# A change to a kernel

A Trainium2 kernel in Tile. Each change is traced through the code before it is run; then its result is given, and at the end why.

## The inputs

From the reference program:

~~~python
kernel_name = 'mk_recurrent_d1_jaxref_r4_6f8e87'
~~~

The reference program's inputs, by name, type and shape:

~~~text
L0_attn_x: float32 [4, 512, 512]
L0_attn_w_qkv: float32 [512, 1536]
L0_attn_w_out: float32 [512, 512]
L0_attn_q_gamma: float32 [32]
L0_attn_k_gamma: float32 [32]
L0_ffn_wq_gate: int32 [1408, 512]
L0_ffn_s_gate: float32 [1408]
L0_ffn_wq_up: int32 [1408, 512]
L0_ffn_s_up: float32 [1408]
L0_ffn_wq_down: int32 [512, 1408]
L0_ffn_s_down: float32 [512]
~~~

## The kernel

This version passes the check below. Parts that the changes do not touch are left out, as marked.

~~~python
from contextlib import ExitStack
import numpy as np
import concourse.bass as bass
import concourse.tile as tile
from concourse import mybir
from concourse.bass import ts
from concourse.masks import make_identity
from concourse._compat import with_exitstack
F32 = mybir.dt.float32
F32R = mybir.dt.float32r
U32 = mybir.dt.uint32
I32 = mybir.dt.int32
AF = mybir.ActivationFunctionType
ALU = mybir.AluOpType
AX = mybir.AxisListType
PSUM = bass.MemoryType.PSUM
P = 128
B, N, D = 4, 512, 512
NH, HD = 16, 32
HID = 1408
NT = N // P
NC = D // P
NF = HID // P
HPG = P // HD
LN_EPS = 1e-5
RMS_EPS = 1e-6
THETA = 10000.0
ZERO_POINT = 128.0
BIG = 1e30
EXACT_MAX = 4096.0
def rope_table():
    exponent = np.arange(0, HD, 2, dtype=np.float32) / np.float32(HD)
    inv_freq = np.float32(1.0) / np.float32(THETA) ** exponent
    freqs = np.arange(N, dtype=np.float32)[:, None] * inv_freq[None, :]
    emb = np.concatenate((freqs, freqs), axis=-1)
    sign = np.where(np.arange(HD) < HD // 2, -1.0, 1.0).astype(np.float32)
    k = np.stack((np.cos(emb), np.sin(emb) * sign), axis=1)
    q = k * np.float32(-1.0 / np.sqrt(HD))
    return np.ascontiguousarray(np.stack((q, k), axis=1).astype(np.float32))
@with_exitstack
def interleaved(
    ctx: ExitStack,
    tc: tile.TileContext,
    x: bass.AP,
    w_qkv: bass.AP,
    w_out: bass.AP,
    q_gamma: bass.AP,
    k_gamma: bass.AP,
    wq_gate: bass.AP,
    s_gate: bass.AP,
    wq_up: bass.AP,
    s_up: bass.AP,
    wq_down: bass.AP,
    s_down: bass.AP,
    rope: bass.AP,
    out: bass.AP,
    wide: bass.AP,
):
    nc = tc.nc
    xf = x.rearrange("b t d -> (b t) d")
# ... lines 61 to 70 stand in the diff
    ps_v = ctx.enter_context(tc.tile_pool(name="ps_v", bufs=1, space=PSUM))
    ps_d = ctx.enter_context(tc.tile_pool(name="ps_d", bufs=1, space=PSUM))
    ctx.enter_context(tc.manual_schedule())
    def work(name):
        return wk.tile([P, N], F32, tag="wk", name=name)
    def bank_a(name):
        return ps_a.tile([P, 512], F32, tag="a", name=name)
    def bank_t(name):
# ... lines 79 to 84 stand in the diff
            xt = xp.tile([P, D], F32, tag="x", name=f"x_{b}_{t}")
            nc.sync.dma_start(xt, xf[ts(b * NT + t, P), :])
# ... lines 87 to 98 stand in the diff
        nc.scalar.dma_start(gam[:, i, 1, half:HD], g[0:half].partition_broadcast(P))
    tab = const.tile([P, NT, 2, 2, HD], F32, name="tab")
    nc.scalar.dma_start(tab, rope.rearrange("(t p) a c d -> p t a c d", p=P))
    srow = work("srow")
    at = 0
    for s in (s_gate, s_up):
        n = s.shape[0] // P
        nc.scalar.dma_start(srow[at : at + n, 0:P], s.rearrange("(c p) -> c p", p=P))
# ... lines 107 to 116 stand in the diff
        out=mask,
        in_=mask,
        compare_op=ALU.is_ge,
        fill=BIG,
        base=N - P,
        pattern=[[-1, N]],
        channel_multiplier=1,
    )
    wout = const.tile([P, NC, D], F32, name="wout")
    wgT = const.tile([P, NC, HID], F32R, name="wgT")
    wuT = const.tile([P, NC, HID], F32R, name="wuT")
    wdT = const.tile([P, NF, D], F32R, name="wdT")
    scales = const.tile([P, 2 * NF], F32, name="scales")
    def prepare_scales():
        tp = bank_t("sps")
        nc.tensor.transpose(tp[:, 0:at], srow[0:at, 0:P], ident[0:at, 0:at])
        nc.vector.tensor_copy(scales, tp[:, 0:at])
    def prepare_table():
        tab_f = tab.rearrange("p t a c d -> p t (a c d)")
        gam_f = gam.rearrange("p a c d -> p (a c d)")
        nc.vector.tensor_tensor(
# ... lines 138 to 193 stand in the diff
        nc.vector.tensor_reduce(row, largest, AX.X, ALU.max)
        tp = bank_t("largest_t")
# ... lines 196 to 208 stand in the diff
            st = small.tile([P, nc.vector.BN_STATS_DIM], F32, tag="st", name=f"st_{b}_{t}")
# ... lines 210 to 225 stand in the diff
        tp3 = tp.rearrange("p (c r) -> p c r", r=P)
# ... lines 227 to 299 stand in the diff
                bank = bank_a(f"sc_{self.id}_{j}")
# ... lines 301 to 308 stand in the diff
                self.banks.append(bank)
# ... lines 310 to 323 stand in the diff
                    accum_out=least,
                )
                nc.scalar.activation(
                    pr,
                    pr,
                    AF.Exp,
                    bias=least,
                    scale=-1.0,
                    accum_out=self.sums[:, self.t, j : j + 1],
                )
                self.probs.append(pr)
        def turn(self, n, scalar):
            tp = bank_t(f"pt_{self.id}_{n}")
            pT = ptp.tile([P, N], F32, tag="pT", name=f"pT_{self.id}_{n}")
            for i in range(self.per):
                for k in range(self.t + 1):
                    nc.tensor.transpose(
                        tp[:, ts(i * (self.t + 1) + k, P)],
                        self.probs[n * self.per + i][:, ts(k, P)],
# ... lines 343 to 365 stand in the diff
                    )
        def spread_sums(self):
            nc.vector.reciprocal(self.sums, self.sums)
            self.spread = work(f"spread_{self.id}")
            nc.gpsimd.tensor_copy(
                heads(self.spread),
                self.sums.rearrange("p t j -> p (t j)")
                .unsqueeze(2)
                .to_broadcast([P, NT * HPG, HD]),
            )
        def divide(self):
            tp = bank_t(f"rt_{self.id}")
            for t in range(NT):
# ... lines 379 to 389 stand in the diff
            bank = bank_a(f"h{i}_{b}_{f}")
            for c in range(NC):
                for a in (xh, xl):
                    nc.tensor.matmul(
                        bank,
                        lhsT=w[:, c, ts(f, P)],
                        rhs=a[:, c, :],
                        start=(c == 0 and a is xh),
                        stop=(c == NC - 1 and a is xl),
# ... lines 399 to 412 stand in the diff
            for a in range(2):
                nc.tensor.matmul(
                    bank,
                    lhsT=h[:, i, a, ts(t, P)],
                    rhs=wdT[:, f, :],
                    start=(i == 0 and a == 0),
                    stop=(f == fs[-1] and a == 1),
                )
        def add():
            at = acc[:, t, :]
            if g == 0:
                nc.vector.tensor_copy(at, bank)
            else:
                nc.vector.tensor_tensor(at, bank, at, ALU.add)
            if g == NC - 1:
                nc.gpsimd.tensor_tensor(at, at, sdown, ALU.mult)
        return add
    def gate_all(b):
        for t in range(NT):
            nc.scalar.activation(acc[:, t, :], acc[:, t, :], AF.Silu)
    def project_out(b, t):
        xr = xp.tile([P, D], F32, tag="x", name=f"xr_{b}_{t}")
        nc.sync.dma_start(xr, xf[ts(b * NT + t, P), :])
        bank = bank_a(f"so_{b}_{t}")
# ... lines 437 to 443 stand in the diff
            )
        o = work(f"o_{b}_{t}")
# ... lines 446 to 575 stand in the diff
    last.divide()
    for t in range(NT):
        project_out(B - 1, t)
@with_exitstack
def in_float32(
    ctx: ExitStack,
    tc: tile.TileContext,
    x: bass.AP,
    w_qkv: bass.AP,
    w_out: bass.AP,
    q_gamma: bass.AP,
    k_gamma: bass.AP,
    wq_gate: bass.AP,
    s_gate: bass.AP,
    wq_up: bass.AP,
    s_up: bass.AP,
    wq_down: bass.AP,
    s_down: bass.AP,
    rope: bass.AP,
    out: bass.AP,
):
    nc = tc.nc
    xf = x.rearrange("b t d -> (b t) d")
    of = out.rearrange("b t d -> (b t) d")
    const = ctx.enter_context(tc.tile_pool(name="const", bufs=1))
    xp = ctx.enter_context(tc.tile_pool(name="xp", bufs=2 * NT))
    xtp = ctx.enter_context(tc.tile_pool(name="xtp", bufs=1))
    seq = ctx.enter_context(tc.tile_pool(name="seq", bufs=4))
    pp = ctx.enter_context(tc.tile_pool(name="pp", bufs=6))
    ptp = ctx.enter_context(tc.tile_pool(name="ptp", bufs=6))
    wk = ctx.enter_context(tc.tile_pool(name="wk", bufs=8))
    small = ctx.enter_context(tc.tile_pool(name="small", bufs=4))
    ps_acc = ctx.enter_context(tc.tile_pool(name="ps_acc", bufs=4, space=PSUM))
    ps_mm = ctx.enter_context(tc.tile_pool(name="ps_mm", bufs=3, space=PSUM))
    ps_pv = ctx.enter_context(tc.tile_pool(name="ps_pv", bufs=1, space=PSUM))
    def work(name, dtype=F32):
        return wk.tile([P, N], dtype, tag="wk", name=name)
# ... lines 613 to 617 left out
    def evacuate(dst, src):
        copies[0] += 1
        if copies[0] % 2:
            nc.vector.tensor_copy(dst, src)
        else:
            nc.scalar.copy(dst, src)
    def load_x(b):
        tiles = []
        for t in range(NT):
            xt = xp.tile([P, D], F32, tag="x", name=f"x_{b}_{t}")
            nc.sync.dma_start(xt, xf[ts(b * NT + t, P), :])
            tiles.append(xt)
        return tiles
    ident = const.tile([P, P], F32, name="ident")
    make_identity(nc, ident)
    x_next = load_x(0)
    wqkv = const.tile([P, NC, 3 * D], F32, name="wqkv")
    for c in range(NC):
        nc.sync.dma_start(wqkv[:, c, :], w_qkv[ts(c, P), :])
    mask = const.tile([P, N], F32, name="mask")
    nc.gpsimd.memset(mask, 0.0)
    nc.gpsimd.affine_select(
# ... lines 640 to 643 left out
        base=N - P,
        pattern=[[-1, N]],
        channel_multiplier=1,
    )
    gam = const.tile([P, 2, 2, HD], F32, name="gam")
    half = HD // 2
    for i, g in enumerate((q_gamma, k_gamma)):
        nc.sync.dma_start(gam[:, i, 0, :], g.partition_broadcast(P))
        nc.sync.dma_start(gam[:, i, 1, 0:half], g[half:HD].partition_broadcast(P))
        nc.sync.dma_start(gam[:, i, 1, half:HD], g[0:half].partition_broadcast(P))
    tab = const.tile([P, NT, 2, 2, HD], F32, name="tab")
    nc.sync.dma_start(tab, rope.rearrange("(t p) a c d -> p t a c d", p=P))
    tab_f = tab.rearrange("p t a c d -> p t (a c d)")
    gam_f = gam.rearrange("p a c d -> p (a c d)")
    nc.vector.tensor_tensor(
        tab_f, tab_f, gam_f.unsqueeze(1).to_broadcast([P, NT, 4 * HD]), ALU.mult
    )
    wout = const.tile([P, NC, D], F32, name="wout")
    nc.sync.dma_start(wout, w_out.rearrange("(c p) m -> p c m", p=P))
    scales = const.tile([P, 2 * NF + NC], F32, name="scales")
    srow = work("srow")
    at = 0
    for s in (s_gate, s_up, s_down):
        n = s.shape[0] // P
# ... lines 668 to 670 left out
    nc.tensor.transpose(sps[:, 0:at], srow[0:at, 0:P], ident[0:at, 0:at])
    nc.vector.tensor_copy(scales, sps[:, 0:at])
    wgT = const.tile([P, NC, HID], F32, name="wgT")
    wuT = const.tile([P, NC, HID], F32, name="wuT")
    wdT = const.tile([P, NF, D], F32, name="wdT")
    def prepare(src, scale, n, dst, name):
        raw = work(f"raw_{name}", I32)
        nc.sync.dma_start(raw[:, : n * P], src)
        wf = work(f"wf_{name}")
        nc.vector.tensor_scalar(
            wf[:, : n * P], raw[:, : n * P], -ZERO_POINT, scale, ALU.add, ALU.mult
        )
        tp = mm_bank(f"wt_{name}")
        for c in range(n):
            nc.tensor.transpose(tp[:, ts(c, P)], wf[:, ts(c, P)], ident)
        tp3 = tp[:, : n * P].rearrange("p (c r) -> p c r", r=P)
        evacuate(dst, tp3)
    def preparations():
        for i, (src, dst) in enumerate(((wq_gate, wgT), (wq_up, wuT))):
            for f in range(NF):
                col = i * NF + f
                yield (src[ts(f, P), :], scales[:, col : col + 1], NC, dst[:, :, ts(f, P)], f"{i}_{f}")
        for m in range(NC):
            for f in range(0, NF, 4):
                n = min(4, NF - f)
                col = 2 * NF + m
                yield (
                    wq_down[ts(m, P), f * P : (f + n) * P],
                    scales[:, col : col + 1],
                    n,
                    wdT[:, f : f + n, ts(m, P)],
                    f"2_{m}_{f}",
                )
    todo = list(preparations())
    def normalise(b, x_tiles):
        xnT = xtp.tile([P, NC, N], F32, tag="xnT", name=f"xnT_{b}")
        mv = small.tile([P, NT, 2], F32, tag="mv", name=f"mv_{b}")
        for t in range(NT):
            st = small.tile([P, nc.vector.BN_STATS_DIM], F32, tag="st", name=f"st_{b}_{t}")
            nc.vector.bn_stats(st, x_tiles[t])
            nc.vector.bn_aggr(mv[:, t, :], st)
        rstd = small.tile([P, NT], F32, tag="ln_rstd", name=f"ln_rstd_{b}")
        nc.vector.tensor_scalar_add(rstd, mv[:, :, 1], LN_EPS)
        nc.scalar.sqrt(rstd, rstd)
        nc.vector.reciprocal(rstd, rstd)
        for t in range(NT):
            xn = work(f"xn_{b}_{t}")
            nc.vector.tensor_scalar(
                xn, x_tiles[t], mv[:, t, 0:1], rstd[:, t : t + 1], ALU.subtract, ALU.mult
            )
            tp = mm_bank(f"xnt_{b}_{t}")
            for c in range(NC):
                nc.tensor.transpose(tp[:, ts(c, P)], xn[:, ts(c, P)], ident)
            tp3 = tp.rearrange("p (c r) -> p c r", r=P)
            evacuate(xnT[:, :, ts(t, P)], tp3)
        return xnT
    def project_qkv(b, xnT):
        qT = seq.tile([P, NC, N], F32, tag="seq", name=f"qT_{b}")
        kT = seq.tile([P, NC, N], F32, tag="seq", name=f"kT_{b}")
        v = seq.tile([P, NT, D], F32, tag="seq", name=f"v_{b}")
        def rotated(t):
            banks = []
            for i in range(3):
                bank = acc_bank(f"qk_{b}_{t}_{i}") if i < 2 else mm_bank(f"v_{b}_{t}")
                for c in range(NC):
                    nc.tensor.matmul(
                        bank,
# ... lines 738 to 744 left out
            ss = small.tile([P, 2, NH], F32, tag="ss", name=f"ss_{b}_{t}")
            for i in range(2):
                sq = work(f"sq_{b}_{t}_{i}")
# ... lines 748 to 754 left out
            res = []
            for i in range(2):
# ... lines 757 to 764 left out
                qc = work(f"qc_{b}_{t}_{i}")
                qc3 = qc.rearrange("p (h d) -> p h d", d=HD)
                cos = tab[:, t, i, 0, :].unsqueeze(1).to_broadcast([P, NH, HD])
                nc.gpsimd.tensor_tensor(qc3, qn3, cos, ALU.mult)
                qs = work(f"qs_{b}_{t}_{i}")
                qs3 = qs.rearrange("p (h d) -> p h d", d=HD)
                for lo, hi in ((0, half), (half, 0)):
                    sin = tab[:, t, i, 1, lo : lo + half].unsqueeze(1)
# ... lines 773 to 781 left out
        def turn(t, pair):
            for i, dst in enumerate((qT, kT)):
                tp = mm_bank(f"qkt_{b}_{t}_{i}")
                for g in range(NC):
                    nc.tensor.transpose(tp[:, ts(g, P)], pair[i][:, ts(g, P)], ident)
                evacuate(dst[:, :, ts(t, P)], tp.rearrange("p (g r) -> p g r", r=P))
        before = None
        for t in range(NT):
            pair = rotated(t)
            if before is not None:
                turn(*before)
            before = (t, pair)
        turn(*before)
        return qT, kT, v
    def attention(b, qT, kT, v, between):
        oT = seq.tile([P, NC, N], F32, tag="seq", name=f"oT_{b}")
        sums, pvs = {}, {}
        def scores(g, t):
            if t == 0:
                sums[g] = small.tile([P, NT, HPG], F32, tag="sums", name=f"sums_{b}_{g}")
            keys = (t + 1) * P
            banks = []
            for j in range(HPG):
                bank = acc_bank(f"sc_{b}_{g}_{t}_{j}")
                rows = slice(j * HD, (j + 1) * HD)
                nc.tensor.matmul(
                    bank[:, :keys],
                    lhsT=qT[rows, g, ts(t, P)],
                    rhs=kT[rows, g, :keys],
                    start=True,
                    stop=True,
                )
                banks.append(bank)
            least = small.tile([P, HPG], F32, tag="least", name=f"least_{b}_{g}_{t}")
            probs = []
            for j in range(HPG):
                pr = pp.tile([P, N], F32, tag="pr", name=f"pr_{b}_{g}_{t}_{j}")
                nc.vector.tensor_tensor_reduce(
                    out=pr[:, :keys],
                    in0=banks[j][:, :keys],
                    in1=mask[:, N - keys :],
                    scale=1.0,
                    scalar=3.0e38,
                    op0=ALU.add,
                    op1=ALU.min,
                    accum_out=least[:, j : j + 1],
                )
                nc.scalar.activation(
                    pr[:, :keys],
                    pr[:, :keys],
                    AF.Exp,
                    bias=least[:, j : j + 1],
                    scale=-1.0,
                    accum_out=sums[g][:, t, j : j + 1],
                )
                probs.append(pr)
            return probs
        def values(g, t, probs):
            if t == 0:
                pvs[g] = ps_pv.tile([P, N], F32, tag="pv", name=f"pv_{b}_{g}")
            keys = (t + 1) * P
            turned = []
            for j in range(HPG):
                tp = mm_bank(f"pt_{b}_{g}_{t}_{j}")
                for k in range(t + 1):
                    nc.tensor.transpose(tp[:, ts(k, P)], probs[j][:, ts(k, P)], ident)
                pT = ptp.tile([P, N], F32, tag="pT", name=f"pT_{b}_{g}_{t}_{j}")
                evacuate(pT[:, :keys], tp[:, :keys])
                turned.append(pT)
            for k in range(t + 1):
                for j in range(HPG):
                    head = g * HPG + j
                    nc.tensor.matmul(
                        pvs[g][j * HD : (j + 1) * HD, ts(t, P)],
                        lhsT=v[:, k, ts(head, HD)],
                        rhs=turned[j][:, ts(k, P)],
                        start=(k == 0),
                        stop=(k == t),
                    )
            if t == NT - 1:
                finish(g)
# ... lines 863 to 875 left out
        before = None
# ... lines 877 to 885 left out
    def project_out(b, oT):
        s = seq.tile([P, NT, D], F32, tag="seq", name=f"s_{b}")
        for t in range(NT):
            bank = mm_bank(f"so_{b}_{t}")
            for g in range(NC):
                nc.tensor.matmul(
                    bank,
                    lhsT=oT[:, g, ts(t, P)],
                    rhs=wout[:, g, :],
                    start=(g == 0),
                    stop=(g == NC - 1),
                )
            evacuate(s[:, t, :], bank)
        return s
    def ffn(b, xnT, s, x_tiles):
        down = [acc_bank(f"dn_{b}_{t}") for t in range(NT)]
# ... lines 902 to 918 left out
        def contract(f, h):
            for t in range(NT):
                nc.tensor.matmul(
                    down[t],
                    lhsT=h[:, ts(t, P)],
                    rhs=wdT[:, f, :],
                    start=(f == 0),
                    stop=(f == NF - 1),
                )
        before = None
# ... lines 929 to 941 left out
        x_tiles = x_next
        xnT = normalise(b, x_tiles)
        qT, kT, v = project_qkv(b, xnT)
# ... lines 945 to 950 left out
        oT = attention(b, qT, kT, v, between)
        s = project_out(b, oT)
        ffn(b, xnT, s, x_tiles)
def attn_times_ffn(tc: tile.TileContext, *args: bass.AP):
    nc = tc.nc
    with tc.tile_pool(name="flag", bufs=1) as flag:
# ... lines 957 to 974 left out
def kernel(**inputs):
# ... lines 976 to 981 left out
    for name, a in given.items():
        arrays[f"in_{name}"] = a
        args.append(
            nc.dram_tensor(f"in_{name}", a.shape, mybir.dt.from_np(a.dtype), kind="ExternalInput").ap()
        )
    args.append(nc.dram_tensor("out_0", (B, N, D), F32, kind="ExternalOutput").ap())
# ... lines 988 to 991 left out
~~~

## The check

Each version is built for the chip and then run in the instruction-level simulator with its race detector on. The run must end, and the outputs must be finite and agree with the reference within bounds. A version can fail by a data race, a semaphore race, a deadlock, NaN or inf, wrong values, a read of memory that it has not written, or a refusal by the build. The simulator fills memory that was never written with NaN and refuses most reads of bytes that still belong to an earlier tile. Tile gives a tile its slot at its first write; tiles of one tag take their slots in the order in which the code first writes them, while other ready work may be reordered; a deadlock over slots is found when the kernel is built.

## Change 1, to the kernel above

~~~diff
--- before.py
+++ after.py
@@ -61,10 +61,13 @@
     of = out.rearrange("b t d -> (b t) d")
     const = ctx.enter_context(tc.tile_pool(name="const", bufs=1))
     seq = ctx.enter_context(tc.tile_pool(name="seq", bufs=1))
-    xp = ctx.enter_context(tc.tile_pool(name="xp", bufs=NT + 1))
+    two = ctx.enter_context(tc.tile_pool(name="two", bufs=2))
+    xp = ctx.enter_context(tc.tile_pool(name="xp", bufs=NT))
     pp = ctx.enter_context(tc.tile_pool(name="pp", bufs=6))
     ptp = ctx.enter_context(tc.tile_pool(name="ptp", bufs=4))
-    wk = ctx.enter_context(tc.tile_pool(name="wk", bufs=5))
+    qp = ctx.enter_context(tc.tile_pool(name="qp", bufs=NT))
+    tp_ = ctx.enter_context(tc.tile_pool(name="tmp", bufs=3))
+    wk = ctx.enter_context(tc.tile_pool(name="wk", bufs=3))
     small = ctx.enter_context(tc.tile_pool(name="small", bufs=4))
     ps_a = ctx.enter_context(tc.tile_pool(name="ps_a", bufs=4, space=PSUM))
     ps_t = ctx.enter_context(tc.tile_pool(name="ps_t", bufs=2, space=PSUM))
@@ -79,6 +82,11 @@
         return ps_t.tile([P, 512], F32, tag="t", name=name)
     def heads(a):
         return a.rearrange("p (h d) -> p h d", d=HD)
+    def copy(scalar, dst, src):
+        if scalar:
+            nc.scalar.copy(dst, src)
+        else:
+            nc.vector.tensor_copy(dst, src)
     def load_x(b):
         tiles = []
         for t in range(NT):
@@ -87,12 +95,13 @@
             tiles.append(xt)
         return tiles
     half = HD // 2
-    chunks = [list(range(3 * g, min(3 * g + 3, NF))) for g in range(NC)]
-    FC = len(chunks[0])
+    first = NF - 3 * (NC - 1)
+    chunks = [list(range(first))] + [list(range(first + 3 * g, first + 3 * g + 3)) for g in range(NC - 1)]
+    FC = 3
     ident = const.tile([P, P], F32, name="ident")
     make_identity(nc, ident)
     x_tiles = [load_x(0)] + [None] * (B - 1)
-    gam = const.tile([P, 2, 2, HD], F32, name="gam")
+    gam = work("gam")[:, 0 : 4 * HD].rearrange("p (a c d) -> p a c d", a=2, c=2)
     for i, g in enumerate((q_gamma, k_gamma)):
         nc.scalar.dma_start(gam[:, i, 0, :], g.partition_broadcast(P))
         nc.scalar.dma_start(gam[:, i, 1, 0:half], g[half:HD].partition_broadcast(P))
@@ -107,10 +116,14 @@
         at += n
     sdown = const.tile([P, D], F32, name="sdown")
     nc.scalar.dma_start(sdown, s_down.partition_broadcast(P))
-    wqkv = const.tile([P, NC, 3 * D], F32, name="wqkv")
-    for i in range(3):
+    wqkv = const.tile([P, NC, 3, NC, P], F32, name="wqkv")
+    def load_wqkv(groups):
         for c in range(NC):
-            nc.sync.dma_start(wqkv[:, c, ts(i, D)], w_qkv[ts(c, P), ts(i, D)])
+            nc.sync.dma_start(
+                wqkv[:, c, :, groups, :],
+                w_qkv[ts(c, P), :].rearrange("p (i g d) -> p i g d", i=3, g=NC)[:, :, groups, :],
+            )
+    load_wqkv(slice(0, 1))
     mask = const.tile([P, N], F32, name="mask")
     nc.gpsimd.memset(mask, 0.0)
     nc.gpsimd.affine_select(
@@ -138,56 +151,60 @@
             tab_f, tab_f, gam_f.unsqueeze(1).to_broadcast([P, NT, 4 * HD]), ALU.mult
         )
     def preparations():
-        for f in range(NF):
-            for name, src, dst in (("g", wq_gate, wgT), ("u", wq_up, wuT)):
-                yield src[ts(f, P), :], NC, dst[:, :, ts(f, P)], f"{name}_{f}"
-        for f in range(0, NF, 4):
-            n = min(4, NF - f)
-            for m in range(NC):
-                yield (
-                    wq_down[ts(m, P), f * P : (f + n) * P],
-                    n,
-                    wdT[:, f : f + n, ts(m, P)],
-                    f"d_{m}_{f}",
-                )
+        down = 0
+        for fs in chunks:
+            for f in fs:
+                for name, src, dst in (("g", wq_gate, wgT), ("u", wq_up, wuT)):
+                    yield src[ts(f, P), :], NC, dst[:, :, ts(f, P)], f"{name}_{f}"
+            while down <= fs[-1]:
+                n = min(4, NF - down)
+                for m in range(NC):
+                    yield (
+                        wq_down[ts(m, P), down * P : (down + n) * P],
+                        n,
+                        wdT[:, down : down + n, ts(m, P)],
+                        f"d_{m}_{down}",
+                    )
+                down += n
     todo = list(preparations())
     n_prep = len(todo)
-    n_down = n_prep - 2 * NF
     largest = const.tile([P, n_prep], F32, name="largest")
     loaded, ready = [], []
-    def load_weights(n, pool, tag):
-        for _ in range(n):
-            if todo:
-                src, k, dst, name = todo.pop(0)
-                raw = pool.tile([P, N], F32, tag=tag, name=f"w_{name}")
-                nc.sync.dma_start(raw[:, : k * P].bitcast(U32), src.bitcast(U32))
-                loaded.append((raw, k, dst, name))
-    def centre_weights(n):
-        for _ in range(n):
-            if loaded:
-                raw, k, dst, name = loaded.pop(0)
-                wf = raw[:, : k * P]
-                nc.gpsimd.tensor_scalar_add(wf, wf.bitcast(U32), -ZERO_POINT)
-                ready.append((wf, k, dst, name))
+    def load_weights():
+        if todo:
+            src, k, dst, name = todo.pop(0)
+            raw = xp.tile([P, N], F32, tag="x", name=f"w_{name}")[:, : k * P]
+            nc.sync.dma_start(raw.bitcast(U32), src.bitcast(U32))
+            loaded.append((raw, k, dst, name))
+    def convert_weights():
+        raw, k, dst, name = loaded.pop(0)
+        nc.scalar.copy(raw, raw.bitcast(U32))
+        ready.append((raw, k, dst, name))
     prepared = [0]
-    def turn_weights(n):
+    def turn_weights():
+        raw, k, dst, name = ready.pop(0)
+        tp = bank_t(f"wt_{name}")
+        for c in range(k):
+            nc.tensor.transpose(tp[:, ts(c, P)], raw[:, ts(c, P)], ident)
+        i = prepared[0]
+        prepared[0] += 1
+        nc.vector.tensor_scalar(
+            dst,
+            tp[:, : k * P].rearrange("p (c r) -> p c r", r=P),
+            -ZERO_POINT,
+            None,
+            ALU.add,
+            ALU.max,
+            accum_out=largest[:, i : i + 1],
+        )
+    def weights(n):
         for _ in range(n):
             if ready:
-                wf, k, dst, name = ready.pop(0)
-                tp = bank_t(f"wt_{name}")
-                for c in range(k):
-                    nc.tensor.transpose(tp[:, ts(c, P)], wf[:, ts(c, P)], ident)
-                i = prepared[0]
-                prepared[0] += 1
-                nc.vector.tensor_scalar(
-                    dst,
-                    tp[:, : k * P].rearrange("p (c r) -> p c r", r=P),
-                    0.0,
-                    None,
-                    ALU.add,
-                    ALU.max,
-                    accum_out=largest[:, i : i + 1],
-                )
+                turn_weights()
+        while loaded and len(ready) < 2:
+            convert_weights()
+        while todo and len(ready) + len(loaded) < NT:
+            load_weights()
     def find_wide():
         assert prepared[0] == n_prep
         row = small.tile([P, 1], F32, tag="row", name="largest_row")
@@ -196,13 +213,19 @@
         nc.tensor.transpose(tp[0:1, 0:P], row, ident)
         nc.vector.tensor_reduce(row[0:1, :], tp[0:1, 0:P], AX.X, ALU.max)
         nc.vector.tensor_single_scalar(wide, row[0:1, :], EXACT_MAX, ALU.is_gt)
-    qT = seq.tile([P, NC, N], F32, name="qT")
-    kT = seq.tile([P, NC, N], F32, name="kT")
-    v = seq.tile([P, NT, D], F32, name="v")
+    qT = seq.tile([P, N], F32, name="qT")
+    kT = seq.tile([P, N], F32, name="kT")
+    oT = seq.tile([P, NC, N], F32, name="oT")
+    xnT = seq.tile([P, NC, N], F32, name="xnT")
     xh = seq.tile([P, NC, N], F32R, name="xh")
     xl = seq.tile([P, NC, N], F32R, name="xl")
     acc = seq.tile([P, NT, D], F32, name="acc")
-    room = ctx.enter_context(tc.tile_pool(name="room", bufs=1))
+    h = seq.tile([P, FC, 2, N], F32R, name="h")
+    minus_half = const.tile([P, 2 * HPG], F32, name="minus_half")
+    nc.gpsimd.memset(minus_half, -0.5)
+    def inverse_root(dst, a, eps):
+        nc.gpsimd.tensor_scalar_add(dst, a, eps)
+        nc.gpsimd.tensor_tensor(dst, dst, minus_half[:, : dst.shape[-1]], ALU.pow)
     def ln_stats(b):
         mv = small.tile([P, NT, 2], F32, tag="mv", name=f"mv_{b}")
         for t in range(NT):
@@ -210,16 +233,14 @@
             nc.vector.bn_stats(st, x_tiles[b][t])
             nc.vector.bn_aggr(mv[:, t, :], st)
         rstd = small.tile([P, NT], F32, tag="ln_rstd", name=f"ln_rstd_{b}")
-        nc.vector.tensor_scalar_add(rstd, mv[:, :, 1], LN_EPS)
-        nc.scalar.sqrt(rstd, rstd)
-        nc.vector.reciprocal(rstd, rstd)
+        inverse_root(rstd, mv[:, :, 1], LN_EPS)
         return mv, rstd
-    def ln_apply(b, t, mv, rstd):
+    def ln_apply(b, t, mv, rstd, engine):
         xt = x_tiles[b][t]
-        nc.vector.tensor_scalar(
+        engine.tensor_scalar(
             xt, xt, mv[:, t, 0:1], rstd[:, t : t + 1], ALU.subtract, ALU.mult
         )
-    def ln_turn(b, t, xnT):
+    def ln_turn(b, t):
         tp = bank_t(f"xnt_{b}_{t}")
         for c in range(NC):
             nc.tensor.transpose(tp[:, ts(c, P)], x_tiles[b][t][:, ts(c, P)], ident)
@@ -227,73 +248,66 @@
         cols = ts(t, P)
         nc.scalar.copy(xnT[:, :, cols], tp3)
         nc.scalar.copy(xh[:, :, cols], tp3)
-        nc.vector.tensor_tensor(xl[:, :, cols], tp3, xh[:, :, cols].bitcast(F32), ALU.subtract)
-    def project(b, t, xnT, extras):
-        banks = []
-        for i in range(3):
-            bank = bank_a(f"qkv{i}_{b}_{t}")
+        nc.gpsimd.tensor_tensor(
+            xl[:, :, cols], xnT[:, :, cols], xh[:, :, cols].bitcast(F32), ALU.subtract
+        )
+    class Projection:
+        def __init__(self, b, g):
+            self.b, self.g = b, g
+            self.v = two.tile([P, NT, P], F32, tag="v", name=f"v_{b}_{g}")
+            self.banks, self.qk = {}, {}
+        def product(self, t):
+            bank = bank_a(f"qkv_{self.b}_{self.g}_{t}")[:, : 3 * P]
             for c in range(NC):
                 nc.tensor.matmul(
-                    bank,
+                    bank.rearrange("p (i d) -> p i d", i=3),
                     lhsT=xnT[:, c, ts(t, P)],
-                    rhs=wqkv[:, c, ts(i, D)],
+                    rhs=wqkv[:, c, :, self.g, :],
                     start=(c == 0),
                     stop=(c == NC - 1),
                 )
-            banks.append(bank)
-            for e in extras[i]:
-                e()
-        ss = small.tile([P, 2, NH], F32, tag="ss", name=f"ss_{b}_{t}")
-        res = []
-        for i in range(2):
-            sq = work(f"sq_{b}_{t}_{i}")
-            nc.scalar.activation(sq, banks[i], AF.Square)
-            bank3 = heads(banks[i])
-            qc, qs = (
-                pp.tile([P, N], F32, tag="pr", name=f"q{c}_{b}_{t}_{i}") for c in "cs"
+            self.banks[t] = bank
+        def rotate(self, t):
+            bank = self.banks[t]
+            name = f"{self.b}_{self.g}_{t}"
+            sq = tp_.tile([P, 2 * P], F32, tag="tmp", name=f"sq_{name}")
+            nc.scalar.activation(sq, bank[:, : 2 * P], AF.Square)
+            nc.scalar.copy(self.v[:, t, :], bank[:, 2 * P :])
+            qk = qp.tile([P, 2 * P], F32, tag="qk", name=f"qk_{name}")
+            qs = tp_.tile([P, 2 * P], F32, tag="tmp", name=f"qs_{name}")
+            def four(a):
+                return a.rearrange("p (i h d) -> p i h d", i=2, d=HD)
+            def table(k, cols):
+                a = tab[:, t, :, k, cols]
+                return a.unsqueeze(2).to_broadcast([P, 2, HPG, a.shape[-1]])
+            bank4 = four(bank[:, : 2 * P])
+            nc.vector.tensor_tensor(four(qk), bank4, table(0, slice(0, HD)), ALU.mult)
+            for lo, hi in ((0, half), (half, 0)):
+                lo, hi = slice(lo, lo + half), slice(hi, hi + half)
+                nc.vector.tensor_tensor(
+                    four(qs)[:, :, :, lo], bank4[:, :, :, hi], table(1, lo), ALU.mult
+                )
+            ss = small.tile([P, 2 * HPG], F32, tag="ss", name=f"ss_{name}")
+            nc.vector.tensor_reduce(ss, heads(sq), AX.X, ALU.add)
+            nc.gpsimd.tensor_tensor(qk, qk, qs, ALU.add)
+            inverse_root(ss, ss, HD * RMS_EPS)
+            nc.gpsimd.tensor_tensor(
+                heads(qk), heads(qk), ss.unsqueeze(2).to_broadcast([P, 2 * HPG, HD]), ALU.mult
             )
-            cos = tab[:, t, i, 0, :].unsqueeze(1).to_broadcast([P, NH, HD])
-            nc.vector.tensor_tensor(heads(qc), bank3, cos, ALU.mult)
-            for lo, hi in ((0, half), (half, 0)):
-                sin = tab[:, t, i, 1, lo : lo + half].unsqueeze(1)
-                nc.vector.tensor_tensor(
-                    heads(qs)[:, :, lo : lo + half],
-                    bank3[:, :, hi : hi + half],
-                    sin.to_broadcast([P, NH, half]),
-                    ALU.mult,
-                )
-            nc.vector.tensor_reduce(ss[:, i, :], heads(sq), AX.X, ALU.add)
-            nc.gpsimd.tensor_tensor(qc, qc, qs, ALU.add)
-            res.append(qc)
-        nc.scalar.copy(v[:, t, :], banks[2])
-        nc.vector.tensor_scalar(ss, ss, 1.0 / HD, RMS_EPS, ALU.mult, ALU.add)
-        nc.scalar.sqrt(ss, ss)
-        nc.vector.reciprocal(ss, ss)
-        for i in range(2):
-            nc.gpsimd.tensor_tensor(
-                heads(res[i]),
-                heads(res[i]),
-                ss[:, i, :].unsqueeze(2).to_broadcast([P, NH, HD]),
-                ALU.mult,
-            )
-        return res
-    def turn(b, t, pair):
-        for i, dst in enumerate((qT, kT)):
-            tp = bank_t(f"qkt_{b}_{t}_{i}")
-            for g in range(NC):
-                nc.tensor.transpose(tp[:, ts(g, P)], pair[i][:, ts(g, P)], ident)
-            tp3 = tp.rearrange("p (g r) -> p g r", r=P)
-            if i == 0:
-                nc.scalar.copy(dst[:, :, ts(t, P)], tp3)
-            else:
-                nc.vector.tensor_copy(dst[:, :, ts(t, P)], tp3)
+            self.qk[t] = qk
+        def turn(self):
+            for i, dst in enumerate((qT, kT)):
+                tp = bank_t(f"qkt{i}_{self.b}_{self.g}")
+                for t in range(NT):
+                    nc.tensor.transpose(tp[:, ts(t, P)], self.qk[t][:, ts(i, P)], ident)
+                copy(i == 0, dst, tp)
     class Step:
-        def __init__(self, b, g, t, sums, pv):
-            self.b, self.g, self.t, self.sums, self.pv = b, g, t, sums, pv
+        def __init__(self, b, g, t, v, sums, pv):
+            self.b, self.g, self.t, self.v, self.sums, self.pv = b, g, t, v, sums, pv
             self.keys = (t + 1) * P
             self.id = f"{b}_{g}_{t}"
             self.per = min(HPG, N // self.keys)
-            self.probs, self.turned = [], []
+            self.rooms, self.probs, self.turned = [], [], []
         def scores(self):
             self.banks = []
             for j in range(HPG):
@@ -301,8 +315,8 @@
                 rows = slice(j * HD, (j + 1) * HD)
                 nc.tensor.matmul(
                     bank[:, : self.keys],
-                    lhsT=qT[rows, self.g, ts(self.t, P)],
-                    rhs=kT[rows, self.g, : self.keys],
+                    lhsT=qT[rows, ts(self.t, P)],
+                    rhs=kT[rows, : self.keys],
                     start=True,
                     stop=True,
                 )
@@ -310,14 +324,16 @@
             self.least = small.tile([P, HPG], F32, tag="least", name=f"least_{self.id}")
         def probabilities(self, *js):
             for j in js:
-                pr = pp.tile([P, N], F32, tag="pr", name=f"pr_{self.id}_{j}")
-                pr = pr[:, : self.keys]
+                i = j % self.per
+                if i == 0:
+                    self.rooms.append(pp.tile([P, N], F32, tag="pr", name=f"pr_{self.id}_{j}"))
+                pr = self.rooms[-1][:, i * self.keys : (i + 1) * self.keys]
                 least = self.least[:, j : j + 1]
                 nc.vector.tensor_tensor_reduce(
                     out=pr,
                     in0=self.banks[j][:, : self.keys],
                     in1=mask[:, N - self.keys :],
-                    scale=1.0,
+                    scale=float(HD),
                     scalar=3.0e38,
                     op0=ALU.add,
                     op1=ALU.min,
@@ -343,23 +359,14 @@
                         ident,
                     )
             used = self.per * self.keys
-            if scalar:
-                nc.scalar.copy(pT[:, :used], tp[:, :used])
-            else:
-                nc.vector.tensor_copy(pT[:, :used], tp[:, :used])
+            copy(scalar, pT[:, :used], tp[:, :used])
             self.turned += [pT[:, i * self.keys : (i + 1) * self.keys] for i in range(self.per)]
-        def turn_01(self):
-            self.turn(0, scalar=False)
-            self.turn(1, scalar=False)
-        def turn_23(self):
-            self.turn(2, scalar=True)
-            self.turn(3, scalar=False)
         def values(self):
             for k in range(self.t + 1):
                 for j in range(HPG):
                     nc.tensor.matmul(
                         self.pv[j * HD : (j + 1) * HD, ts(self.t, P)],
-                        lhsT=v[:, k, ts(self.g * HPG + j, HD)],
+                        lhsT=self.v[:, k, ts(j, HD)],
                         rhs=self.turned[j][:, ts(k, P)],
                         start=(k == 0),
                         stop=(k == self.t),
@@ -379,11 +386,11 @@
                 nc.tensor.transpose(tp[:, ts(t, P)], self.spread[:, ts(t, P)], ident)
             rT = work(f"rT_{self.id}")
             nc.scalar.copy(rT, tp)
-            nc.vector.tensor_tensor(qT[:, self.g, :], self.pv, rT, ALU.mult)
-    def steps(b, g):
+            nc.vector.tensor_tensor(oT[:, self.g, :], self.pv, rT, ALU.mult)
+    def steps(b, g, v):
         sums = small.tile([P, NT, HPG], F32, tag="sums", name=f"sums_{b}_{g}")
         pv = ps_v.tile([P, N], F32, tag="pv", name=f"pv_{b}_{g}")
-        return [Step(b, g, t, sums, pv) for t in range(NT)]
+        return [Step(b, g, t, v, sums, pv) for t in range(NT)]
     def hidden(b, f):
         banks = []
         for i, w in enumerate((wgT, wuT)):
@@ -399,14 +406,14 @@
                     )
             banks.append(bank)
         return banks
-    def gated(b, f, banks, h):
+    def gated(b, f, banks, to):
         sil = work(f"sil_{b}_{f}")
         gate, up = (scales[:, i * NF + f : i * NF + f + 1] for i in range(2))
         nc.scalar.activation(sil, banks[0], AF.Silu, scale=gate)
         nc.vector.scalar_tensor_tensor(sil, banks[1], up, sil, ALU.mult, ALU.mult)
-        nc.scalar.copy(h[:, 0, :], sil)
-        nc.gpsimd.tensor_tensor(h[:, 1, :], sil, h[:, 0, :].bitcast(F32), ALU.subtract)
-    def contract(b, g, t, h):
+        nc.scalar.copy(to[:, 0, :], sil)
+        nc.gpsimd.tensor_tensor(to[:, 1, :], sil, to[:, 0, :].bitcast(F32), ALU.subtract)
+    def contract(b, g, t):
         bank = ps_d.tile([P, D], F32, tag="dn", name=f"dn_{b}_{g}_{t}")
         fs = chunks[g]
         for i, f in enumerate(fs):
@@ -437,7 +444,7 @@
         for g in range(NC):
             nc.tensor.matmul(
                 bank,
-                lhsT=qT[:, g, ts(t, P)],
+                lhsT=oT[:, g, ts(t, P)],
                 rhs=wout[:, g, :],
                 start=(g == 0),
                 stop=(g == NC - 1),
@@ -446,130 +453,114 @@
         nc.vector.tensor_tensor(o, bank, acc[:, t, :], ALU.mult)
         nc.gpsimd.tensor_tensor(o, o, xr, ALU.add)
         nc.sync.dma_start(of[ts(b * NT + t, P), :], o)
-    def first_projection():
-        xnT = room.tile([P, NC, N], F32, tag="room", name="xnT_0")
-        mv, rstd = ln_stats(0)
-        for t in range(NT):
-            ln_apply(0, t, mv, rstd)
-        ln_turn(0, 0, xnT)
-        prepare_table()
-        load_weights(4, ptp, "pT")
-        def weights():
-            turn_weights(2)
-            centre_weights(2)
-            if len(todo) > n_down:
-                load_weights(2, ptp, "pT")
-        before = None
-        for t in range(NT):
-            extras = [[weights] for _ in range(3)]
-            if t + 1 < NT:
-                extras[0].append(lambda t=t: ln_turn(0, t + 1, xnT))
-            if before is not None:
-                extras[1].append(lambda before=before: turn(0, *before))
-            before = (t, project(0, t, xnT, extras))
-            if t == 0:
-                nc.sync.dma_start(wout, w_out.rearrange("(c p) m -> p c m", p=P))
-        weights()
-        prepare_scales()
-        assert len(todo) == n_down and not ready and not loaded
-        return lambda: turn(0, *before)
-    def later_projection(b, last):
-        xnT = room.tile([P, NC, N], F32, tag="room", name=f"xnT_{b}")
-        ln_turn(b, 0, xnT)
-        pairs = {}
-        def normal(t):
-            return lambda: ln_turn(b, t, xnT)
-        def result(t):
-            return lambda: project_out(b - 1, t)
-        def turned(t):
-            return lambda: turn(b, t, pairs[t])
-        plan = [
-            [[last.turn_01], [last.turn_23], [last.values, last.spread_sums, normal(1)]],
-            [[last.divide, normal(2)], [lambda: gate_all(b - 1), result(0)], [turned(0), result(1)]],
-            [[result(2), normal(3)], [turned(1)], [result(3)]],
-            [[], [turned(2)], []],
-        ]
-        for t in range(NT):
-            pairs[t] = project(b, t, xnT, plan[t])
-        return turned(3)
-    def hidden_window(b, g, fills):
-        h = room.tile([P, FC, 2, N], F32R, tag="room", name=f"hc_{b}_{g}")
-        for i, f in enumerate(chunks[g]):
+    def hidden_window(b, g, last, fresh):
+        fs = chunks[g]
+        for i, f in enumerate(fs):
             banks = hidden(b, f)
-            for e in fills[i]:
-                e()
+            if b == 0:
+                weights(2)
+            if i == 0:
+                if last is not None:
+                    last.turn(0, scalar=False)
+                    last.turn(1, scalar=False)
+                fresh.turn()
+            if i == 1 and last is not None:
+                last.turn(2, scalar=True)
+                last.turn(3, scalar=False)
             gated(b, f, banks, h[:, i])
-        for e in sum(fills[len(chunks[g]) :], []):
-            e()
-        return h
-    def attention_window(b, g, h):
-        s = steps(b, g)
+        if last is not None:
+            last.values()
+            last.spread_sums()
+    def attention_window(b, g, s, fresh, late):
+        def project(t):
+            if fresh is not None:
+                if fresh.b != b:
+                    ln_turn(fresh.b, t)
+                fresh.product(t)
+            if b == 0:
+                weights(1)
+        def rotate(t):
+            if fresh is not None:
+                fresh.rotate(t)
         s[0].scores()
         s[0].probabilities(0, 1, 2, 3)
-        add = contract(b, g, 0, h)
+        for e in late:
+            e()
+        add = contract(b, g, 0)
+        s[1].scores()
         add()
-        s[1].scores()
-        s[1].probabilities(0, 1, 2)
-        add = contract(b, g, 1, h)
+        s[1].probabilities(0, 1, 2, 3)
+        project(0)
         s[0].turn(0, scalar=False)
-        s[1].probabilities(3)
+        rotate(0)
+        add = contract(b, g, 1)
+        s[0].values()
         add()
-        s[0].values()
         s[2].scores()
-        s[2].probabilities(0)
-        s[1].turn(0, scalar=False)
-        s[2].probabilities(1)
-        s[1].turn(1, scalar=True)
-        add = contract(b, g, 2, h)
+        s[2].probabilities(0, 1, 2, 3)
+        project(1)
+        s[1].turn(0, scalar=True)
+        s[1].turn(1, scalar=False)
+        rotate(1)
+        add = contract(b, g, 2)
         s[1].values()
-        s[2].probabilities(2, 3)
         add()
         s[3].scores()
+        s[3].probabilities(0, 1)
+        project(2)
         s[2].turn(0, scalar=True)
-        s[3].probabilities(0)
+        s[3].probabilities(2)
         s[2].turn(1, scalar=False)
-        s[3].probabilities(1)
+        s[3].probabilities(3)
+        add = contract(b, g, 3)
         s[2].turn(2, scalar=True)
-        add = contract(b, g, 3, h)
-        s[3].probabilities(2)
         s[2].turn(3, scalar=False)
+        add()
+        rotate(2)
+        project(3)
         s[2].values()
-        add()
-        s[3].probabilities(3)
-        return s[3]
-    last = None
-    for b in range(B):
-        tail = later_projection(b, last) if b else first_projection()
-        for g in range(NC):
-            if g == 0:
-                fills = [[tail], [], [], []]
-            else:
-                fills = [
-                    [last.turn_01],
-                    [last.turn_23],
-                    [last.values, last.spread_sums],
-                    [last.divide],
-                ]
-            if b == 0 and g < 3:
-                load_weights(4, wk, "wk")
-                def weights():
-                    centre_weights(2)
-                    turn_weights(2)
-                fills[1].append(weights)
-                fills[2].append(weights)
-            h = hidden_window(b, g, fills)
-            if b == 0 and g == 3:
-                find_wide()
-            if g == 1 and b + 1 < B:
-                x_tiles[b + 1] = load_x(b + 1)
-            if g == NC - 1 and b + 1 < B:
-                mv, rstd = ln_stats(b + 1)
-            last = attention_window(b, g, h)
-            if g == NC - 1 and b + 1 < B:
-                for t in range(NT):
-                    ln_apply(b + 1, t, mv, rstd)
-    last.turn_01()
-    last.turn_23()
+        rotate(3)
+    units = [(b, g) for b in range(B) for g in range(NC)]
+    def prologue():
+        mv, rstd = ln_stats(0)
+        for t in range(NT):
+            ln_apply(0, t, mv, rstd, nc.vector)
+        prepare_table()
+        fresh = Projection(0, 0)
+        for t in range(NT):
+            ln_turn(0, t)
+        load_wqkv(slice(1, NC))
+        for t in range(NT):
+            weights(2)
+            fresh.product(t)
+            fresh.rotate(t)
+        prepare_scales()
+        return fresh
+    fresh, last, norm = prologue(), None, None
+    for u, (b, g) in enumerate(units):
+        hidden_window(b, g, last, fresh)
+        if (b, g) == (0, 1):
+            nc.sync.dma_start(wout, w_out.rearrange("(c p) m -> p c m", p=P))
+        if g == NC - 1 and b + 1 < B:
+            x_tiles[b + 1] = load_x(b + 1)
+            mv, rstd = ln_stats(b + 1)
+            for t in range(NT):
+                ln_apply(b + 1, t, mv, rstd, nc.gpsimd)
+        if (b, g) == (0, NC - 1):
+            find_wide()
+        late = []
+        if last is not None:
+            late.append(last.divide)
+        if g == 0 and b:
+            gate_all(b - 1)
+            for t in range(NT):
+                late.append(lambda t=t: project_out(b - 1, t))
+        s = steps(b, g, fresh.v)
+        fresh = Projection(*units[u + 1]) if u + 1 < len(units) else None
+        attention_window(b, g, s, fresh, late)
+        last = s[3]
+    for n in range(HPG):
+        last.turn(n, scalar=n % 2)
     gate_all(B - 1)
     last.values()
     last.spread_sums()
~~~

### Trace

1. The diff, in order.
   - Pools: `two` (2), `qp` (4) and `tmp` (3) are new; `xp` goes from 5 to 4 buffers and `wk` from 5 to 3. `copy` is new.
   - Chunks: the short chunk comes first. `gam` moves into `wk`, and `wqkv` becomes [P,4,3,4,128], loaded by group.
   - Weights: `preparations` is reordered. Raw tiles sit in `xp`, ScalarE converts them, and the -128 moves to the PSUM evacuation.
   - `seq`: `qT`/`kT` shrink to one group; `oT`, `xnT` and `h` are permanent; `room` goes.
   - Norms: `inverse_root` uses GpSimd `ALU.pow`; `ln_apply` takes an engine; `xl` is computed on GpSimd.
   - `Projection` works per group. `Step` packs probabilities into rooms, with `scale=float(HD)`.
   - `hidden_window`, `attention_window`, prologue and main loop are rewritten.

2. Chunks. `first = 11 - 9 = 2`, giving [0,1], [2,3,4], [5,6,7], [8,9,10]. All 11 indices appear once, and `FC = 3` holds the longest. `add` copies at g=0 and multiplies `sdown` at g=3, so the sum is complete.

3. Are weights prepared before use? The items are 0-3 (f 0,1), 4-7 (down 0..3), 8-13 (f 2-4), 14-17 (down 4..7), 18-23 (f 5-7), 24-29 (f 8-10), 30-33 (down 8..10): 34 in all.
   - Prologue: t=0 loads 0-3; t=1 converts 0,1; t=2 turns 0,1, converts 2,3 and loads 4,5; t=3 turns 2,3. Prepared: 4, so `hidden(0,0)` and `hidden(0,1)` are covered.
   - Window 0 turns four more: 8, so `contract` at g=0 has down 0..3. Four `project` calls make 12.
   - Window 1: f=2 needs 8,9; f=3 needs 10,11; f=4 needs 12,13, with 14 prepared after i=0. It ends at 18, so 14-17 are done before `wdT[:,4]`. Attention makes 22.
   - Window 2: f=5 and f=6 need up to 21; f=7 needs 22,23, and 26 are prepared by then. It ends at 28, then 32.
   - Window 3: i=0 reaches 34, and f up to 10 needs only 29. `assert prepared[0] == n_prep` holds.

4. `xp` with four slots. The four x tiles are last read by `ln_turn(0, t)`, all before the first `weights(2)`. Afterwards `len(ready) + len(loaded) < NT` caps the live raws at four, and the turns precede the loads. `load_x(1)` comes after item 33 is turned. `project_out` takes slots only after `ln_turn(b, 3)` of the preceding attention window. No slot is requested before its holder's last reader is written.

5. `wk` with three slots. The prologue holds `gam` until `prepare_table` and `srow` until `prepare_scales`; nothing else there calls `work`. Later `spread` lives from the end of the hidden window to `divide`, beside `rT`. `sil` and `o` fit.

6. `pr`, six slots, with `per` = 4,2,1,1. s0 takes 1 and s1 takes 2; s0's turn leaves 2. s2 adds 4: 6. s1's turns leave 4, and s3's first two make 6. Each further s3 tile follows one s2 turn, so the peak is exactly 6. s3 ends with 4, turned in the next hidden window. With the short chunk, i=0 turns 0,1 and i=1 turns 2,3, so all four are turned before `last.values()`. `pT` peaks at 4 in s2 and in s3.

7. PSUM. Buffers are 4+2+1+1 = 8 banks. `product` asks for a bank after `s[1].probabilities(0, 1, 2, 3)`, and `rotate(0)` precedes `s[2].scores()`; likewise `rotate(1)` before `s[3].scores()`. `project(2)` follows two s3 probabilities, which free two banks. Each `dn` bank is added before the next `contract`.

8. Could `pv` deadlock, since `steps` calls tile() before `last.divide`? Its first write is `s[0].values()`, after every `late` entry, including the `divide` that reads the old `pv`. Slots follow the first write, so this closes.

9. Single buffers. `fresh.turn()` overwrites `qT`/`kT` after all old scores. `v` u+2 is first written in attention window u+1, after `last.values()` has read `v` u: two suffice. `qk` has four tiles, all read by `turn` before the next `rotate`. `tmp` holds `sq` and `qs`: 2 of 3. `h` is rewritten only after `contract(b, g, 3)`. For the next batch `ln_turn` overwrites `xnT`, `xh` and `xl` in the g=3 attention window, after the last `hidden(b, f)` and after product (b,3). `acc` is read by `project_out` before `add` with g=0 overwrites it.

10. `oT[:, 3]` is written by `last.divide`, the first `late` entry, before the batch's `project_out`; `oT[:, 0]` is rewritten a window later. At the end the tail turns, multiplies, divides and then projects.

11. Values. The old factor is (ss/32 + eps)^-0.5; the new one is (ss + 32·eps)^-0.5, smaller by √32 for both q and k. The product is 32 times smaller and `scale=float(HD)` restores it. The mask becomes 3.2e31 at most, below 3.0e38, and Exp with scale -1 sends it to 0.
    Transposing uncentred integers and then adding -128 gives the same `dst` and the same `largest`.

12. Shapes. `wqkv[:, c, :, g, :]` is [128,3,128], 384 columns, within a bank. `table` gives [P,2,4,32] or [P,2,4,16], three free dims with a zero step. The Trainium skill's page on DVE scalar operands gives `s3s3d3_tt` three 3-D patterns, and its SBUF page takes partitions apart from element dims, so three free dims fit. Each tensor_tensor there has one PSUM input.

13. GpSimd operands. `xl` now reads `xnT` and `xh`, not `tp3`; `inverse_root`, `ln_apply` and `xl` touch only SBUF. `minus_half[:, :4]` and `[:, :8]` match `rstd` and `ss` and are memset earlier. Is `ALU.pow` accepted there? The Trainium skill does not say; this stays open. ScalarE's in-place conversion reads uint32 and writes fp32 at equal width.

14. Space, bytes per partition.
    - const: 512 + 2048 + 2048 + 24576 + 2048 + 8192 + 3·22528 = 107008, plus 96 + 160 + 32 = 107296.
    - seq: 2048·2 + 5·8192 + 12288 = 57344.
    - Rotating: 4096 + 8192 + 12288 + 8192 + 4096 + 3072 + 6144 = 46080.
    - small, padded to 32: about 1024.
    
    The total is 211744 against about 212992. The old version comes to 107776 + 61440 + 40960 + 1408 = 211584, so growth is 160 bytes. It fits, narrowly.

15. Ordering of DMA. `load_wqkv(slice(1, NC))` writes groups first read by `product` for (0,1), and Tile orders that by the same tile's bytes. `wout` is loaded in unit (0,1) and read first at b=1.

16. Weighing. No certain fault was found. The tightest accesses are the sixth `pr` slot, closed by the turn before each `s[3].probabilities`, and the short-chunk window, closed by the i=1 turns before `last.values()`. The remaining risks are the acceptance of GpSimd `pow` and the thin SBUF margin. The forecast is a pass.

Verdict before the run: it passes the check (chance of passing: 80 in 100).

### Result

The version passed the check. It also gave the right result on a Trainium2 chip.

## Why change 1 passed

A near version deadlocked:

~~~text
DeadlockException: Deadlock detected!
Tile w_g_4_477 (needed by I-478, InstDMACopy from kernel.py::177) is waiting for a slot of tag 'x' of pool 'xp' (bufs=4); all of that tag's slots are held by w_g_2_368, w_g_3_421, w_u_2_370, w_u_3_423.
Tile qkv_0_1_0_465 (needed by I-466, InstMatmult from kernel.py::257) is waiting for a slot of tag 'a' of pool 'ps_a' (bufs=4); all of that tag's slots are held by sc_0_0_1_0_456, sc_0_0_1_1_458, sc_0_0_1_2_460, sc_0_0_1_3_462.
If the tiles on a line above must be live at the same time, raise bufs= for their tag or give some of them another tag.
  line 974, in kernel: with tile.TileContext(nc) as tc:
~~~

From that version to this one (the hunks that bear on the fault; 4 others are left out):

~~~diff
--- before.py
+++ after.py
@@ -480,12 +484,12 @@
                 fresh.rotate(t)
         s[0].scores()
+        s[0].probabilities(0, 1, 2, 3)
         for e in late:
             e()
-        s[0].probabilities(0, 1, 2, 3)
         add = contract(b, g, 0)
         s[1].scores()
-        project(0)
         add()
         s[1].probabilities(0, 1, 2, 3)
+        project(0)
         s[0].turn(0, scalar=False)
         rotate(0)
@@ -494,6 +498,6 @@
         add()
         s[2].scores()
+        s[2].probabilities(0, 1, 2, 3)
         project(1)
-        s[2].probabilities(0, 1, 2, 3)
         s[1].turn(0, scalar=True)
         s[1].turn(1, scalar=False)
@@ -503,9 +507,10 @@
         add()
         s[3].scores()
+        s[3].probabilities(0, 1)
         project(2)
-        s[3].probabilities(0, 1, 2)
         s[2].turn(0, scalar=True)
+        s[3].probabilities(2)
+        s[2].turn(1, scalar=False)
         s[3].probabilities(3)
-        s[2].turn(1, scalar=False)
         add = contract(b, g, 3)
         s[2].turn(2, scalar=True)
~~~

The easiest break is the four-slot `ps_a`. Each `scores()` fills all four banks, and only that step's `probabilities` frees them. `fresh.product(t)` takes a bank from the same tag, and so does each `project_out` in `late`. Here `s[1].probabilities(0, 1, 2, 3)` stands before `project(0)`, the same order holds for s[2] and `project(1)`, and `s[3].probabilities(0, 1)` frees two banks before `project(2)`.

The near version had `project(0)` between `s[1].scores()` and `s[1].probabilities(0, 1, 2, 3)`. Its message names that pair: `qkv_0_1_0_465` waits for tag 'a' while `sc_0_0_1_0_456` to `sc_0_0_1_3_462` hold it. The `w_g_4_477` line follows from it: the turn of `w_g_2_368` in `weights(1)` comes after the blocked product, so no 'x' slot is freed.

By the code, not run separately, the near version had more such places, among them `late` with `project_out` before `s[0].probabilities` at b of 1 or more. The deciding rule comes from the check's text, the message and `manual_schedule()`, which makes each engine issue its instructions in the order written: a slot is taken at first write, in code order within a tag, so when all of that tag's slots are held, the last reader of at least one holder must not depend on the waiting writer or on work that stands behind it on an engine.

The trace in hindsight. The forecast was right. Step 7 decided it; it and step 6 name orders in which the near version differs, though step 7 does not state that `s[2].probabilities` stands before `project(1)`. The recount gives 34 weight items, a `pr` peak of 6, 8 PSUM banks and 211744 bytes against 211584 before. Step 7 did not cover `project_out`, which also takes `ps_a` banks from `late`; `s[0].probabilities(0, 1, 2, 3)` before the loop frees them. The result settles the doubt in step 13, GpSimd `ALU.pow`, and the thin margin in step 14: the build accepted both and the chip gave right values.

To carry over. When new work that takes a bank is interleaved with steps that fill a whole tag, count the slots held at each new first write and check that the releasing reads stand earlier in the code, including work passed in through lists such as `late`.
